# A change to a kernel

A Trainium2 kernel in Tile for eight cores. Each change is traced through the code before it is run; then its result is given, and at the end why.

## The inputs

From the reference program:

~~~python
kernel_name = 'mk_seq_preln_d1_jaxref_r8_15c86d'
~~~

The reference program's inputs, by name, type and shape, before any split over the cores:

~~~text
L0_attn_x: bfloat16 [32, 256, 128]
L0_attn_W_hg: bfloat16 [384, 128]
L0_attn_b_hg: bfloat16 [384]
L0_attn_W_out: bfloat16 [128, 192]
L0_attn_b_out: bfloat16 [128]
L0_attn_h0: bfloat16 [192]
L0_ffn_ln1_g: bfloat16 [128]
L0_ffn_ln1_b: bfloat16 [128]
L0_ffn_ln2_g: bfloat16 [128]
L0_ffn_ln2_b: bfloat16 [128]
L0_ffn_Wq: bfloat16 [128, 128]
L0_ffn_Wk: bfloat16 [128, 128]
L0_ffn_Wv: bfloat16 [128, 128]
L0_ffn_Wo: bfloat16 [128, 128]
L0_ffn_Wg: bfloat16 [128, 8]
L0_ffn_W1: bfloat16 [8, 128, 512]
L0_ffn_b1: bfloat16 [8, 512]
L0_ffn_W2: bfloat16 [8, 512, 128]
L0_ffn_b2: bfloat16 [8, 128]
~~~

## The kernel

This version passes the check below.

~~~python
import math
from concourse import mybir
F32 = mybir.dt.float32
F16 = mybir.dt.float16
BF = mybir.dt.bfloat16
U16 = mybir.dt.uint16
ACT = mybir.ActivationFunctionType
ALU = mybir.AluOpType
AX = mybir.AxisListType
EPS = 1e-5
NS = 4
SC = 1.0 / math.sqrt(8.0)
def input_shard_spec():
    ax = ("core_a", "core_b", "hbm")
    return {"L0_attn_x": (ax, None, None), "L0_ffn_W1": (ax, None, None), "L0_ffn_b1": (ax, None)}
LAT = {"PE": 0.18, "ACT": 0.18, "DVE": 0.12, "POOL": 0.15}
TARDY = 0.04
class Plan:
    def __init__(self, slots):
        self.free = dict.fromkeys(LAT, 0.4)
        self.slots = {k: [0.0] * n for k, n in slots.items()}
        self.ev = {}
        self.live = []
    def add(self, prio, gen):
        self.live.append([prio, gen, 0.0, next(gen)])
    def ready(self, item):
        _, _, clock, r = item
        t = clock if r.dep is None else 0.0
        for d in r.dep or ():
            if d not in self.ev:
                return None
            t = max(t, self.ev[d])
        for a in r.acq:
            if not self.slots[a]:
                return None
            t = max(t, min(self.slots[a]))
        best = None
        for e, dur in r.on:
            st = max(t, self.free[e])
            if best is None or st + dur < best[1]:
                best = (st, st + dur, e, dur)
        return best
    def run(self):
        while self.live:
            pick = None
            for item in self.live:
                b = self.ready(item)
                if b is not None and (pick is None or b[0] + TARDY * item[0] < pick[0]):
                    pick = (b[0] + TARDY * item[0], item, b)
            _, item, (st, _, e, dur) = pick
            r = item[3]
            for a in r.acq:
                self.slots[a].remove(min(self.slots[a]))
            end = st + (r.real or dur)
            self.free[e] = end
            done = end + LAT[e]
            for a in r.rel:
                self.slots[a].append(done)
            for k in r.ev:
                self.ev[k] = done
            item[2] = done
            try:
                item[3] = item[1].send(e)
            except StopIteration:
                self.live.remove(item)
class R:
    def __init__(self, on, dur=None, dep=None, ev=(), acq=(), rel=(), real=None):
        self.on = [(on, dur)] if isinstance(on, str) else on
        self.dep, self.ev, self.real = dep, ev, real
        self.acq, self.rel = acq, rel
def kernel(tc, ins, outs):
    nc = tc.nc
    ins = {k: v[:] for k, v in ins.items()}
    x = ins["L0_attn_x"]
    out = outs[0][:]
    V, S, G, T = nc.vector, nc.scalar, nc.gpsimd, nc.tensor
    with (
        tc.sbuf_pool(name="cst", bufs=1) as cst,
        tc.sbuf_pool(name="wk", bufs=2) as wk,
        tc.sbuf_pool(name="pp", bufs=4) as pp,
        tc.psum_pool(name="big", bufs=2) as big,
        tc.psum_pool(name="pa", bufs=2) as pa,
        tc.psum_pool(name="pcp", bufs=1) as pcp,
        tc.psum_pool(name="pst", bufs=1) as pst,
    ):
        xs = [cst.tile([128, 2, 128], BF, name=f"x{s}") for s in range(NS)]
        whg = cst.tile([96, 4, 128], BF, name="whg")
        bhg = cst.tile([96, 4], BF, name="bhg")
        h0 = cst.tile([96, 2], BF, name="h0")
        wout = cst.tile([128, 192], BF, name="wout")
        vecs = cst.tile([128, 4], BF, name="vecs")
        wq4 = cst.tile([128, 4, 128], BF, name="wq4")
        wg = cst.tile([128, 8], BF, name="wg")
        w1 = cst.tile([128, 512], BF, name="w1")
        b1 = cst.tile([1, 512], BF, name="b1")
        b2 = cst.tile([8, 128], BF, name="b2")
        w2 = cst.tile([128, 8, 4, 128], BF, name="w2")
        woT = cst.tile([97, 2, 128], BF, name="woT")
        nc.sync.dma_start(out=xs[0][:], in_=x[0].rearrange("(p j) d -> p j d", j=2))
        nc.scalar.dma_start(out=whg[:], in_=ins["L0_attn_W_hg"].rearrange("(c p) d -> p c d", p=96))
        S.preload_act_table(ACT.Exp)
        with nc.allow_non_contiguous_dma("tiny vectors"):
            nc.sync.dma_start(out=bhg[:], in_=ins["L0_attn_b_hg"].rearrange("(c p) -> p c", p=96))
            nc.sync.dma_start(out=xs[1][:], in_=x[1].rearrange("(p j) d -> p j d", j=2))
            nc.sync.dma_start(out=h0[:], in_=ins["L0_attn_h0"].rearrange("(c p) -> p c", p=96))
            nc.sync.dma_start(out=wout[:], in_=ins["L0_attn_W_out"])
            nc.sync.dma_start(out=woT[96:97, 1, :], in_=ins["L0_attn_b_out"].unsqueeze(0))
            for s in range(2, NS):
                nc.sync.dma_start(out=xs[s][:], in_=x[s].rearrange("(p j) d -> p j d", j=2))
            for i, n in enumerate(["L0_ffn_ln1_g", "L0_ffn_ln1_b", "L0_ffn_ln2_g", "L0_ffn_ln2_b"]):
                nc.sync.dma_start(out=vecs[:, i : i + 1], in_=ins[n].unsqueeze(1))
        for i, n in enumerate("qkvo"):
            nc.sync.dma_start(out=wq4[:, i, :], in_=ins["L0_ffn_W" + n])
        nc.sync.dma_start(out=w1[:], in_=ins["L0_ffn_W1"][0])
        nc.sync.dma_start(out=b1[:], in_=ins["L0_ffn_b1"])
        nc.sync.dma_start(out=wg[:], in_=ins["L0_ffn_Wg"])
        nc.sync.dma_start(out=b2[:], in_=ins["L0_ffn_b2"])
        nc.sync.dma_start(out=w2[:], in_=ins["L0_ffn_W2"].rearrange("e (p c) d -> p e c d", c=4))
        nhalf = cst.tile([128, 2], F32, name="nhalf")
        mq = cst.tile([96, 1], F32, name="mq")
        idf = cst.tile([128, 128], F32, name="idf")
        ident = cst.tile([128, 128], F16, name="ident")
        identb = cst.tile([128, 128], BF, name="identb")
        n1 = [cst.tile([128, 2, 128], F16, name=f"n1_{i}") for i in range(NS)]
        n2 = [cst.tile([128, 2, 128], F32, name=f"n2_{i}") for i in range(NS)]
        vaug = [cst.tile([128, 2, 16, 9], F16, name=f"vaug{i}") for i in range(NS)]
        hs = [cst.tile([97, 2, 256], F16, name=f"hs{i}") for i in range(NS)]
        qk = [cst.tile([128, 2, 256], F16, name=f"qk{i}") for i in range(NS)]
        qm = [cst.tile([128, 4, 256], F16, name=f"qm{i}") for i in range(NS)]
        x1s = [cst.tile([128, 2, 128], F32, name=f"x1_{i}") for i in range(NS)]
        x2s = [cst.tile([128, 2, 128], F32, name=f"x2_{i}") for i in range(NS)]
        mTs = [cst.tile([128, 2, 128], F16, name=f"mT{i}") for i in range(NS)]
        wts = [cst.tile([128, 2, 8], F32, name=f"wts{i}") for i in range(NS)]
        acs = [cst.tile([128, 2, 128], F32, name=f"ac{i}") for i in range(NS)]
        vecf = cst.tile([128, 4], F32, name="vecf")
        hm = cst.tile([128, 4], F32, name="hm")
        iota8 = cst.tile([128, 2, 8], F32, name="iota8")
        e127 = cst.tile([1, 128], F16, name="e127")
        um = cst.tile([128, 128], F32, name="um")
        A = cst.tile([128, 128], F16, name="A")
        A32 = cst.tile([128, 128], F32, name="A32")
        wg32 = cst.tile([128, 8], F32, name="wg32")
        w1m = cst.tile([128, 4, 128], F16, name="w1m")
        w1f = cst.tile([128, 8, 4, 128], F16, name="w1f")
        wgf = cst.tile([128, 8], F32, name="wgf")
        whc = cst.tile([96, 4, 128], F16, name="whc")
        whT = cst.tile([128, 4, 96], F16, name="whT")
        h0s = cst.tile([96, 2], F32, name="h0s")
        th0 = cst.tile([96, 2], F32, name="th0")
        yo = cst.tile([128, NS, 256], BF, name="yo")
        every = cst.tile([128, NS, 8, 256], BF, name="every")
        def cp(eng, o, i):
            if eng == "ACT":
                S.copy(o, i)
            elif eng == "POOL":
                G.tensor_copy(o, i)
            else:
                V.tensor_copy(o, i)
        plan = Plan({"pa": 2, "pst": 1, "pcp": 1, "big": 2, "pp": 4, "h1": 4})
        plan.ev.update({("x", 0): 2.4, "whg": 3.3, ("x", 1): 3.9, "h0": 4.2, "wout": 4.6, ("x", 2): 5.6, ("x", 3): 6.0,
                        "vecs": 7.4, ("w", 0): 8.0, ("w", 1): 8.3, ("w", 2): 8.7, ("w", 3): 9.0, "w1": 9.4, "b1": 9.8,
                        "wg": 10.2, "b2": 10.5, "w2": 14.5})
        def prep_pool():
            yield R("POOL", 0.03)
            G.memset(nhalf[:], -0.5)
            yield R("POOL", 0.03)
            G.memset(mq[:], -0.25)
            yield R("POOL", 0.15)
            G.memset(idf[:], 0.0)
            yield R("POOL", 0.03, ev=["one0"])
            G.memset(n1[0][:, :, 127:128], 1.0)
            yield R("POOL", 0.5, ev=["idf"])
            G.affine_select(out=idf[:], in_=idf[:], compare_op=ALU.not_equal, fill=1.0, base=0,
                            pattern=[[-1, 128]], channel_multiplier=1)
            yield R("POOL", 0.23, ev=["ident"])
            G.tensor_copy(ident[:], idf[:])
            yield R("POOL", 0.23, ev=["identb"])
            G.tensor_copy(identb[:], idf[:])
            yield R("POOL", 0.2, ev=["woTz"])
            G.memset(woT[96:97, 0, :], 0.0)
            for i in range(NS):
                if i:
                    yield R("POOL", 0.03, ev=[("n1one", i)])
                    G.memset(n1[i][:, :, 127:128], 1.0)
                yield R("POOL", 0.46, ev=[("hsone", i)])
                G.memset(hs[i][96:97, :, :], 1.0)
                yield R("POOL", 0.15, ev=[("vone", i)])
                G.memset(vaug[i][:, :, :, 8:9], 1.0)
                yield R("POOL", 0.03, ev=[("n2one", i)])
                G.memset(n2[i][:, :, 127:128], 1.0)
        def prep_gru():
            for c in (2, 3, 0, 1):
                yield R("DVE", 0.16, dep=["whg"])
                V.tensor_scalar(whc[:, c, 0:127], whg[:, c, 0:127], whg[:, c, 127:128], 2.0 if c < 2 else 1.0,
                                ALU.subtract, ALU.mult)
            yield R("DVE", 0.14, ev=["whc"])
            V.tensor_copy(whc[:, 2:4, 127], bhg[:, 2:4])
            V.tensor_scalar(whc[:, 0:2, 127], bhg[:, 0:2], 2.0, 1.0, ALU.mult, ALU.add)
            yield R("PE", 0.32, dep=["whc", "ident"], acq=["pst"])
            pt = pst.tile([128, 4, 96], F16, name="pt", tag="pst")
            for c in range(4):
                T.transpose(pt[:, c, :], whc[:, c, :], ident[0:96, 0:96])
            yield R("ACT", 0.37, ev=["whT"], rel=["pst"])
            S.copy(whT[:], pt[:])
        def prep_out():
            yield R("PE", 0.21, dep=["wout", "identb"], acq=["pst"])
            pt2 = pst.tile([96, 2, 128], BF, name="pt2", tag="pst")
            for c in range(2):
                T.transpose(pt2[:, c, :], wout[:, 96 * c : 96 * c + 96], identb[:])
            yield R("ACT", 0.26, ev=["woT"], rel=["pst"])
            S.mul(woT[0:96], pt2[:], 0.25)
        def prep_h0():
            yield R("ACT", 0.1, dep=["h0"])
            S.activation(th0[:], h0[:], ACT.Tanh, scale=0.5)
            yield R("DVE", 0.2, ev=["h0s"])
            V.scalar_tensor_tensor(h0s[:], h0[:], 2.0, th0[:], ALU.mult, ALU.max)
            V.tensor_scalar(h0s[:], h0s[:], 1.0, 2.0, ALU.add, ALU.mult)
        def prep_vec():
            yield R("DVE", 0.2, dep=["idf"], ev=["hm"])
            V.reduce_sum(hm[:], idf[:].rearrange("p (r j d) -> p j r d", r=4, j=4), axis=AX.XY)
            yield R("DVE", 0.07, dep=["vecs"], ev=["vecf"])
            V.tensor_copy(vecf[:], vecs[:])
        def prep_moe():
            yield R("POOL", 0.15, dep=["w1"])
            G.iota(iota8[:], pattern=[[0, 2], [1, 8]], base=0, channel_multiplier=0, allow_small_or_imprecise_dtypes=True)
            yield R("POOL", 0.25)
            G.memset(e127[:], 0.0)
            G.memset(e127[:, 127:128], 1.0)
            yield R("POOL", 0.3)
            G.affine_select(out=um[:], in_=idf[:], compare_op=ALU.not_equal, fill=-1.0, base=-127,
                            pattern=[[0, 128]], channel_multiplier=1)
            yield R("DVE", 0.27)
            V.tensor_scalar(A32[:], um[:], vecf[:, 2:3], None, ALU.mult)
            V.tensor_copy(A32[:, 127:128], vecf[:, 3:4])
            yield R("POOL", 0.23, ev=["A"])
            G.tensor_copy(A[:], A32[:])
            yield R("PE", 0.86, dep=["A", "b1"], acq=["pst"])
            pw = pst.tile([128, 512], F32, name="pw", tag="pst")
            T.matmul(pw[:], lhsT=A[:], rhs=w1[:], start=True, stop=False)
            T.matmul(pw[:], lhsT=e127[:], rhs=b1[:], start=False, stop=True)
            e = yield R([("ACT", 0.43), ("DVE", 0.6)], rel=["pst"], ev=["w1m"])
            cp(e, w1m[:].rearrange("d c p -> d p c"), pw[:].rearrange("d (p c) -> d p c", c=4))
        def prep_moe2():
            yield R("POOL", 1.0, dep=["w1m"], ev=["w1f"])
            with tc.collective(replica_groups=[list(range(8))], shared_outs=[w1f[:]], sems=1) as cc:
                (recv,) = cc.sems
                inc = cc.remote_dma_broadcast_einops(w1f[:], w1m[:], remote_sem=recv, repeat="R p c f -> S p R c f")
                cc.wait_inc(recv, inc, acquire=[w1f[:]])
            yield R("POOL", 0.13, dep=["w1f", "wg"])
            G.tensor_copy(wg32[:], wg[:])
            yield R("PE", 0.06, acq=["pst"])
            pw = pst.tile([128, 8], F32, name="pwg", tag="pst")
            T.matmul(pw[:], lhsT=A32[:], rhs=wg32[:], start=True, stop=True)
            yield R("DVE", 0.07, rel=["pst"], ev=["wgf"])
            V.tensor_copy(wgf[:], pw[:])
        def stats(src, name):
            st = wk.tile([128, 2, 6], F32, name=f"st{name}")
            mv = wk.tile([128, 2, 2], F32, name=f"mv{name}")
            for j in range(2):
                V.bn_stats(st[:, j, :], src[:, j, :])
            for j in range(2):
                V.bn_aggr(mv[:, j, :], st[:, j, :])
            return mv
        def ev2(act, dve):
            return [("ACT", act), ("DVE", dve)]
        def front(s):
            yield R("DVE", 0.65, dep=[("x", s)])
            mv = stats(xs[s], "a")
            rs = wk.tile([128, 2], F32, name="rsa")
            V.tensor_scalar(rs[:], mv[:, :, 1], EPS, None, ALU.add)
            yield R("POOL", 0.66)
            G.tensor_tensor(rs[:], rs[:], nhalf[:], ALU.pow)
            yield R("DVE", 0.45)
            for j in range(2):
                V.tensor_scalar(n1[s][:, j, 0:127], xs[s][:, j, 0:127], mv[:, j, 0:1], rs[:, j : j + 1],
                                ALU.subtract, ALU.mult)
            yield R("PE", 0.21, acq=["pa"])
            pn = pa.tile([128, 2, 128], F16, name="pn", tag="pa")
            for j in range(2):
                T.transpose(pn[:, j, :], n1[s][:, j, :], ident[:])
            e = yield R(ev2(0.26, 0.33), rel=["pa"], ev=[("nT", s)])
            nT = wk.tile([128, 128, 2], F16, name="nT")
            cp(e, nT[:].rearrange("d p j -> d j p"), pn[:])
            nTf = nT[:].rearrange("d p j -> d (p j)")
            yield R("PE", 0.43, dep=[("nT", s), "whT"], acq=["pa"], ev=[("hgg", s)])
            hgg = pa.tile([96, 2, 256], F32, name="hgg", tag="pa")
            for c in range(2):
                T.matmul(hgg[:, c, :], lhsT=whT[:, 2 + c, :], rhs=nTf, start=True, stop=True)
            yield R("ACT", 0.48, dep=[("hgg", s)], rel=["pa"], ev=[("tg", s)])
            tg = wk.tile([96, 2, 256], F16, name="tg")
            S.activation(tg[:], hgg[:], ACT.Tanh, scale=0.5)
            yield R("PE", 0.43, dep=[("hgg", s)], acq=["pa"], ev=[("hgh", s)])
            hgh = pa.tile([96, 2, 256], F32, name="hgh", tag="pa")
            for c in range(2):
                T.matmul(hgh[:, c, :], lhsT=whT[:, c, :], rhs=nTf, start=True, stop=True)
            yield R("ACT", 0.57, ev=[("th", s)])
            th = wk.tile([96, 2, 256], F16, name="th")
            S.activation(th[:], hgh[:], ACT.Tanh, scale=0.25, bias=mq[:])
            yield R("DVE", 0.2, dep=[("tg", s)])
            z2 = wk.tile([96, 2, 256], F16, name="z2")
            V.tensor_scalar(z2[:], tg[:], 1.0, None, ALU.add)
            yield R("DVE", 0.2, dep=[("tg", s)])
            ca = wk.tile([96, 2, 256], F16, name="ca")
            V.tensor_scalar(ca[:], tg[:], -0.5, 0.5, ALU.mult, ALU.add)
            yield R("DVE", 0.6, dep=[("th", s)], rel=["pa"])
            u = wk.tile([96, 2, 256], F16, name="u")
            V.scalar_tensor_tensor(u[:], th[:], 1.0, hgh[:], ALU.add, ALU.max)
            yield R("DVE", 0.34)
            cb = wk.tile([96, 2, 256], F16, name="cb")
            V.tensor_mul(cb[:], u[:], z2[:])
            for c in range(2):
                yield R("DVE", 0.65, dep=["h0s", ("hsone", s), ("th", s)], ev=[("hs", s, c)])
                V.tensor_tensor_scan(hs[s][0:96, c, :], ca[:, c, :], cb[:, c, :], h0s[:, c : c + 1], ALU.mult, ALU.add)
            yield R("PE", 0.43, acq=["pa"], dep=["woT", "woTz", ("hs", s, 1)])
            py = pa.tile([128, 2, 128], F32, name="py", tag="pa")
            for j in range(2):
                T.matmul(py[:, j, :], lhsT=hs[s][:, 0, j::2], rhs=woT[:, 0, :], start=True, stop=False)
                T.matmul(py[:, j, :], lhsT=hs[s][:, 1, j::2], rhs=woT[:, 1, :], start=False, stop=True)
            yield R("DVE", 0.34, rel=["pa"])
            x1 = x1s[s]
            V.tensor_add(x1[:], py[:], xs[s][:])
            yield R("DVE", 0.65)
            mv = stats(x1, "b")
            r2 = wk.tile([128, 2], F32, name="r2")
            V.tensor_scalar(r2[:], mv[:, :, 1], 1.0 + EPS, EPS * EPS, ALU.mult, ALU.add)
            yield R("POOL", 0.66)
            G.tensor_tensor(r2[:], r2[:], nhalf[:], ALU.pow)
            mvs[s] = mv
            plan.add(20 + s, residual(s))
            yield R("DVE", 0.51)
            nh = wk.tile([128, 2, 128], F16, name="nh")
            for j in range(2):
                V.tensor_scalar(nh[:, j, :], x1[:, j, :], mv[:, j, 0:1], r2[:, j : j + 1], ALU.subtract, ALU.mult)
            yield R("PE", 0.21, acq=["pa"])
            ph = pa.tile([128, 2, 128], F16, name="ph", tag="pa")
            for j in range(2):
                T.transpose(ph[:, j, :], nh[:, j, :], ident[:])
            yield R("DVE", 0.32, rel=["pa"], ev=[("hT", s)])
            hT = wk.tile([128, 2, 128], F16, name="hT")
            V.tensor_scalar(hT[:], ph[:], vecf[:, 0:1], vecf[:, 1:2], ALU.mult, ALU.add)
            hTf = hT[:].rearrange("d j p -> d (j p)")
            yield R("PE", 0.43, acq=["pa"], dep=[("hT", s), ("w", 0), ("w", 1)], ev=[("pq", s)])
            pq = pa.tile([128, 2, 256], F32, name="pq", tag="pa")
            T.matmul(pq[:, 0, :], lhsT=wq4[:, 0, :], rhs=hTf, start=True, stop=True)
            T.matmul(pq[:, 1, :], lhsT=wq4[:, 1, :], rhs=hTf, start=True, stop=True)
            e = yield R(ev2(0.43, 0.6), rel=["pa"], ev=[("qk", s)])
            cp(e, qk[s][:], pq[:])
            yield R("PE", 0.21, acq=["pa"], dep=[("pq", s), ("w", 2)], ev=[("pv", s)])
            pv = pa.tile([128, 2, 128], F32, name="pv", tag="pa")
            for j in range(2):
                T.matmul(pv[:, j, :], lhsT=hT[:, j, :], rhs=wq4[:, 2, :], start=True, stop=True)
            for j in range(4):
                yield R("DVE", 0.2, dep=[("qk", s)], ev=[("qm", s, j)])
                V.tensor_scalar(qm[s][:, j, :], qk[s][:, 0, :], hm[:, j : j + 1], None, ALU.mult)
                if j == 0:
                    e = yield R(ev2(0.26, 0.33), rel=["pa"], ev=[("vaug", s)], dep=[("pv", s), ("vone", s)])
                    cp(e, vaug[s][:, :, :, 0:8], pv[:].rearrange("p j (h d) -> p j h d", d=8))
        mvs = {}
        def residual(s):
            mv = mvs[s]
            yield R("POOL", 0.2, dep=[("hT", s)])
            r1 = wk.tile([128, 2], F32, name="r1")
            G.tensor_scalar(r1[:], mv[:, :, 1], 1.0, EPS, ALU.mult, ALU.add)
            yield R("POOL", 0.66)
            G.tensor_tensor(r1[:], r1[:], nhalf[:], ALU.pow)
            for j in range(2):
                yield R("POOL", 0.76, ev=[("x2", s, j)])
                G.tensor_scalar(x2s[s][:, j, :], x1s[s][:, j, :], mv[:, j, 0:1], r1[:, j : j + 1], ALU.subtract, ALU.mult)
        pcs, scs, ps = {}, {}, {}
        def heads(hp):
            return [(hp % 4) + 8 * (hp // 4), (hp % 4) + 8 * (hp // 4) + 4]
        def scores(s):
            for hp in range(8):
                yield R("PE", 0.5, acq=["big"], dep=[("qm", s, hp % 4)], ev=[("sc", s, hp)])
                sc = scs[s, hp] = big.tile([128, 2, 2, 256], F32, name="sc", tag="big")
                for kt in range(2):
                    for i, h in enumerate(heads(hp)):
                        r, j = h // 4, h % 4
                        T.matmul(sc[:, i, kt, :], lhsT=qk[s][32 * r : 32 * r + 32, 1, 128 * kt : 128 * kt + 128],
                                 rhs=qm[s][32 * r : 32 * r + 32, j, :], start=True, stop=True)
        def exps(s):
            for hp in range(8):
                yield R("ACT", 0.904, acq=["pp"], rel=["big"], dep=[("sc", s, hp)], ev=[("p", s, hp)])
                p = ps[s, hp] = pp.tile([128, 2, 2, 256], BF, name="p")
                S.activation(p[:], scs[s, hp][:], ACT.Exp, scale=SC)
        def pvs(s):
            for hp in range(8):
                yield R("PE", 0.3, acq=["pcp"] if hp == 0 else [], rel=["pp"], dep=[("p", s, hp), ("vaug", s)], ev=[("pc", s, hp)])
                if hp == 0:
                    pcs[s] = pcp.tile([128, 2, 16, 9], F32, name="pc", tag="pcp")
                p = ps[s, hp]
                for i, h in enumerate(heads(hp)):
                    for qt in range(2):
                        for kt in range(2):
                            T.matmul(pcs[s][:, qt, h, :], lhsT=p[:, i, kt, 128 * qt : 128 * qt + 128],
                                     rhs=vaug[s][:, kt, h, :], start=(kt == 0), stop=(kt == 1))
        def post(s):
            yield R("DVE", 0.1, dep=[("pc", s, 7)])
            pc = pcs[s]
            rec = wk.tile([128, 2, 16], F32, name="rec")
            V.reciprocal(rec[:], pc[:, :, :, 8])
            yield R("DVE", 0.36, rel=["pcp"])
            cx = wk.tile([128, 2, 16, 8], F16, name="cx")
            V.tensor_tensor(cx[:], pc[:, :, :, 0:8], rec[:].unsqueeze(3).to_broadcast([128, 2, 16, 8]), ALU.mult)
            yield R("PE", 0.21, acq=["pst"])
            pcT = pst.tile([128, 2, 128], F16, name="pcT", tag="pst")
            for j in range(2):
                T.transpose(pcT[:, j, :], cx[:, j].rearrange("p h d -> p (h d)"), ident[:])
            yield R("DVE", 0.33, rel=["pst"])
            cT = wk.tile([128, 2, 128], F16, name="cT")
            V.tensor_copy(cT[:], pcT[:])
            yield R("PE", 0.21, acq=["pst"], ev=[("po", s)])
            po = pst.tile([128, 2, 128], F32, name="po", tag="pst")
            for j in range(2):
                T.matmul(po[:, j, :], lhsT=cT[:, j, :], rhs=wq4[:, 3, :], start=True, stop=True)
            yield R("DVE", 0.34, rel=["pst"], dep=[("po", s), ("x2", s, 1)])
            x3 = wk.tile([128, 2, 128], F32, name="x3")
            V.tensor_add(x3[:], po[:], x2s[s][:])
            yield R("DVE", 0.65)
            mv = stats(x3, "c")
            rs = wk.tile([128, 2], F32, name="rsc")
            V.tensor_scalar(rs[:], mv[:, :, 1], EPS, None, ALU.add)
            yield R("POOL", 0.66, ev=[("rsc", s)])
            G.tensor_tensor(rs[:], rs[:], nhalf[:], ALU.pow)
            yield R("DVE", 0.51, dep=[("rsc", s), ("n2one", s)], ev=[("n2", s)])
            for j in range(2):
                V.tensor_scalar(n2[s][:, j, 0:127], x3[:, j, 0:127], mv[:, j, 0:1], rs[:, j : j + 1],
                                ALU.subtract, ALU.mult)
            yield R("POOL", 0.55, dep=[("rsc", s)], ev=[("ac", s)])
            G.tensor_tensor(acs[s][:], x3[:], x1s[s][:], ALU.add)
            yield R("PE", 0.45, acq=["pst"], dep=[("n2", s)])
            pm = pst.tile([128, 2, 128], F32, name="pm", tag="pst")
            for j in range(2):
                T.transpose(pm[:, j, :], n2[s][:, j, :], idf[:])
            yield R("DVE", 0.33, rel=["pst"], ev=[("n2T", s)])
            n2T = wk.tile([128, 2, 128], F32, name="n2T")
            V.tensor_copy(n2T[:], pm[:])
            yield R("POOL", 0.33, ev=[("mT", s)], dep=[("n2T", s)])
            G.tensor_copy(mTs[s][:], n2T[:])
            yield R("PE", 0.1, acq=["pst"], dep=[("n2T", s), "wgf"])
            pl = pst.tile([128, 2, 8], F32, name="pl", tag="pst")
            for j in range(2):
                T.matmul(pl[:, j, :], lhsT=n2T[:, j, :], rhs=wgf[:], start=True, stop=True)
            yield R("DVE", 0.07, rel=["pst"])
            lg = wk.tile([128, 2, 8], F32, name="lg")
            V.tensor_copy(lg[:], pl[:])
            yield R("DVE", 0.45, ev=[("dl", s)])
            mx = wk.tile([128, 2, 8], F32, name="mx")
            ix = wk.tile([128, 2, 8], U16, name="ix")
            for j in range(2):
                V.max(mx[:, j, :], lg[:, j, :])
            dl = wk.tile([128, 2], F32, name="dl")
            V.tensor_sub(dl[:], mx[:, :, 0], mx[:, :, 1])
            for j in range(2):
                V.max_index(ix[:, j, :], mx[:, j, :], lg[:, j, :])
            yield R("ACT", 0.1, ev=[("tw", s)])
            tw = wk.tile([128, 2], F32, name="tw")
            S.activation(tw[:], dl[:], ACT.Tanh, scale=0.5)
            yield R("DVE", 0.22, dep=[("dl", s)])
            ixf = wk.tile([128, 2, 2], F32, name="ixf")
            V.tensor_copy(ixf[:], ix[:, :, 0:2])
            m1 = wk.tile([128, 2, 8], F32, name="m1")
            m2 = wk.tile([128, 2, 8], F32, name="m2")
            V.tensor_tensor(m1[:], iota8[:], ixf[:, :, 0:1].to_broadcast([128, 2, 8]), ALU.is_equal)
            V.tensor_tensor(m2[:], iota8[:], ixf[:, :, 1:2].to_broadcast([128, 2, 8]), ALU.is_equal)
            yield R("DVE", 0.45, dep=[("tw", s)])
            w12 = wk.tile([128, 2, 2], F32, name="w12")
            V.tensor_scalar(w12[:, :, 0], tw[:], 0.5, 0.5, ALU.mult, ALU.add)
            V.tensor_scalar(w12[:, :, 1], tw[:], -0.5, 0.5, ALU.mult, ALU.add)
            V.tensor_mul(m1[:], m1[:], w12[:, :, 0:1].to_broadcast([128, 2, 8]))
            V.tensor_mul(m2[:], m2[:], w12[:, :, 1:2].to_broadcast([128, 2, 8]))
            V.tensor_add(wts[s][:], m1[:], m2[:])
            wh = wk.tile([128, 2, 8], F16, name="wh")
            V.tensor_copy(wh[:], wts[s][:])
            yield R("PE", 0.2, acq=["pst"])
            pwt = pst.tile([8, 2, 128], F16, name="pwt", tag="pst")
            for j in range(2):
                T.transpose(pwt[:, j, :], wh[:, j, :], ident[:])
            yield R("DVE", 0.33, rel=["pst"], ev=[("wT", s)])
            wT = wk.tile([8, 2, 128], F16, name="wT")
            V.tensor_copy(wT[:], pwt[:])
            yield R("PE", 0.21, acq=["pst"], dep=[("wT", s), "b2"], ev=[("pb", s)])
            pb = pst.tile([128, 2, 128], F32, name="pb", tag="pst")
            for j in range(2):
                T.matmul(pb[:, j, :], lhsT=wT[:, j, :], rhs=b2[:], start=True, stop=True)
            yield R("DVE", 0.34, rel=["pst"], ev=[("acb", s)], dep=[("pb", s), ("ac", s)])
            V.tensor_add(acs[s][:], pb[:], acs[s][:])
        phs, h1s, ys = {}, {}, {}
        def moe1(s):
            for e in range(8):
                yield R("PE", 0.53, acq=["big"], dep=[("mT", s), "w1f", ("p", NS - 1, 7)], ev=[("h", s, e)])
                ph1 = phs[s, e] = big.tile([128, 4, 256], F32, name="ph1", tag="big")
                for c in range(4):
                    T.matmul(ph1[:, c, :], lhsT=w1f[:, e, c, :], rhs=mTs[s][:].rearrange("d j p -> d (j p)"),
                             start=True, stop=True)
        def gelu(s):
            for e in range(8):
                yield R("ACT", 0.904, acq=["h1"], rel=["big"], dep=[("h", s, e)], ev=[("g", s, e)])
                h1 = h1s[s, e] = pp.tile([128, 4, 256], F16, name="h1")
                S.activation(h1[:], phs[s, e][:], ACT.Gelu_apprx_tanh)
        def moe2(s):
            for e in range(8):
                yield R("PE", 0.54, acq=["pa"], rel=["h1"], dep=[("g", s, e), "w2"], ev=[("y", s, e)])
                h1 = h1s[s, e]
                y2 = ys[s, e] = pa.tile([128, 2, 128], F32, name="y2", tag="pa")
                for j in range(2):
                    for c in range(4):
                        T.matmul(y2[:, j, :], lhsT=h1[:, c, 128 * j : 128 * j + 128], rhs=w2[:, e, c, :],
                                 start=(c == 0), stop=(c == 3))
        def combine(s):
            for e in range(8):
                ac, y2 = acs[s], None
                yield R("DVE", 0.52, rel=["pa"], dep=[("y", s, e), ("acb", s)], ev=[("o", s, e)])
                y2 = ys[s, e]
                for j in range(2):
                    dst = yo[:, s, 128 * j : 128 * j + 128] if e == 7 else ac[:, j, :]
                    V.scalar_tensor_tensor(dst, y2[:, j, :], wts[s][:, j, e : e + 1], ac[:, j, :], ALU.mult, ALU.add)
            yield R("POOL", 1.0)
            with tc.collective(replica_groups=[list(range(8))], shared_outs=[every[:, s]], sems=1) as cc:
                (recv,) = cc.sems
                inc = cc.remote_dma_broadcast_einops(every[:, s], yo[:, s, :], remote_sem=recv, repeat="R p f -> S p R f")
                cc.wait_inc(recv, inc, acquire=[every[:, s]])
            nc.sync.dma_start(out=out.rearrange("(r s) (p j) d -> s p r (j d)", s=NS, j=2)[s], in_=every[:, s])
        plan.add(0, prep_pool())
        plan.add(0, prep_gru())
        plan.add(1, prep_out())
        plan.add(1, prep_h0())
        plan.add(2, prep_vec())
        for s in range(NS):
            plan.add(s, front(s))
            plan.add(s - 8, scores(s))
            plan.add(s - 9, exps(s))
            plan.add(s - 7, pvs(s))
            plan.add(4 * s, post(s))
            plan.add(s + 1, moe1(s))
            plan.add(s, gelu(s))
            plan.add(s, moe2(s))
            plan.add(s, combine(s))
        plan.add(6, prep_moe())
        plan.add(6, prep_moe2())
        E = mybir.EngineType
        with tc.manual_schedule(engines={E.PE, E.Activation, E.DVE, E.Pool}):
            plan.run()
~~~

## The check

Each version is built for the chip and then run in the instruction-level simulator with its race detector on. The run must end, and the outputs must be finite and agree with the reference within bounds. A version can fail by a data race, a semaphore race, a deadlock, NaN or inf, wrong values, a read of memory that it has not written, or a refusal by the build. The simulator fills memory that was never written with NaN and refuses most reads of bytes that still belong to an earlier tile. Tile gives a tile its slot at its first write; tiles of one tag take their slots in the order in which the code first writes them, while other ready work may be reordered; a deadlock over slots is found when the kernel is built.

## Change 1, to the kernel above

~~~diff
--- before.py
+++ after.py
@@ -15,6 +15,11 @@
     return {"L0_attn_x": (ax, None, None), "L0_ffn_W1": (ax, None, None), "L0_ffn_b1": (ax, None)}
 LAT = {"PE": 0.18, "ACT": 0.18, "DVE": 0.12, "POOL": 0.15}
 TARDY = 0.04
+PRI = {"pool": -6.2, "gru": -4.6, "wout": 25.7, "h0": -6.5, "vec": -6.7, "w1": -3.7, "gather": 12.9, "front": [-6.7,
+       3.0, 4.0, 3.6], "scores": [7.2, 6.2, 9.7, 2.0], "exps": [8.7, 2.6, 16.7, 12.0], "pvs": [8.2, 7.2, 10.7,
+       7.1], "post": [1.5, 6.9, 1.4, 7.1], "moe1": [6.2, 12.5, 19.6, 19.8], "gelu": [-0.6, 27.1, 7.7, -7.2],
+       "moe2": [2.8, 20.3, 21.8, 20.0], "combine": [-0.9, 1.3, -2.9, 5.2], "residual": [-5.9, 12.9, 23.8,
+       13.2]}
 class Plan:
     def __init__(self, slots):
         self.free = dict.fromkeys(LAT, 0.4)
@@ -76,7 +81,7 @@
     V, S, G, T = nc.vector, nc.scalar, nc.gpsimd, nc.tensor
     with (
         tc.sbuf_pool(name="cst", bufs=1) as cst,
-        tc.sbuf_pool(name="wk", bufs=2) as wk,
+        tc.sbuf_pool(name="wk", bufs=4) as wk,
         tc.sbuf_pool(name="pp", bufs=4) as pp,
         tc.psum_pool(name="big", bufs=2) as big,
         tc.psum_pool(name="pa", bufs=2) as pa,
@@ -157,17 +162,20 @@
             else:
                 V.tensor_copy(o, i)
         plan = Plan({"pa": 2, "pst": 1, "pcp": 1, "big": 2, "pp": 4, "h1": 4})
-        plan.ev.update({("x", 0): 2.4, "whg": 3.3, ("x", 1): 3.9, "h0": 4.2, "wout": 4.6, ("x", 2): 5.6, ("x", 3): 6.0,
+        plan.ev.update({("sc", -1, 7): 0.0, ("p", -1, 7): 0.0, ("pc", -1, 7): 0.0, ("h", -1, 7): 0.0, ("y", -1, 7): 0.0,
+                        ("g", -1, 7): 0.0, ("x", 0): 2.4, "whg": 3.3, ("x", 1): 3.9, "h0": 4.2, "wout": 4.6, ("x", 2): 5.6, ("x", 3): 6.0,
                         "vecs": 7.4, ("w", 0): 8.0, ("w", 1): 8.3, ("w", 2): 8.7, ("w", 3): 9.0, "w1": 9.4, "b1": 9.8,
                         "wg": 10.2, "b2": 10.5, "w2": 14.5})
+        def VG(eng):
+            return V if eng == "DVE" else G
         def prep_pool():
-            yield R("POOL", 0.03)
+            yield R("POOL", 0.03, ev=["nhalf"])
             G.memset(nhalf[:], -0.5)
-            yield R("POOL", 0.03)
+            yield R("POOL", 0.03, ev=["mq"])
             G.memset(mq[:], -0.25)
             yield R("POOL", 0.15)
             G.memset(idf[:], 0.0)
-            yield R("POOL", 0.03, ev=["one0"])
+            yield R("POOL", 0.03, ev=[("n1one", 0)])
             G.memset(n1[0][:, :, 127:128], 1.0)
             yield R("POOL", 0.5, ev=["idf"])
             G.affine_select(out=idf[:], in_=idf[:], compare_op=ALU.not_equal, fill=1.0, base=0,
@@ -221,7 +229,7 @@
             yield R("DVE", 0.07, dep=["vecs"], ev=["vecf"])
             V.tensor_copy(vecf[:], vecs[:])
         def prep_moe():
-            yield R("POOL", 0.15, dep=["w1"])
+            yield R("POOL", 0.15, dep=["w1", "idf", "vecf"], ev=["iota"])
             G.iota(iota8[:], pattern=[[0, 2], [1, 8]], base=0, channel_multiplier=0, allow_small_or_imprecise_dtypes=True)
             yield R("POOL", 0.25)
             G.memset(e127[:], 0.0)
@@ -264,17 +272,17 @@
         def ev2(act, dve):
             return [("ACT", act), ("DVE", dve)]
         def front(s):
-            yield R("DVE", 0.65, dep=[("x", s)])
+            yield R("DVE", 0.65, dep=[("x", s), "nhalf"])
             mv = stats(xs[s], "a")
             rs = wk.tile([128, 2], F32, name="rsa")
             V.tensor_scalar(rs[:], mv[:, :, 1], EPS, None, ALU.add)
             yield R("POOL", 0.66)
             G.tensor_tensor(rs[:], rs[:], nhalf[:], ALU.pow)
-            yield R("DVE", 0.45)
+            yield R("DVE", 0.45, ev=[("n1", s)])
             for j in range(2):
                 V.tensor_scalar(n1[s][:, j, 0:127], xs[s][:, j, 0:127], mv[:, j, 0:1], rs[:, j : j + 1],
                                 ALU.subtract, ALU.mult)
-            yield R("PE", 0.21, acq=["pa"])
+            yield R("PE", 0.21, acq=["pa"], dep=[("n1", s), ("n1one", s), "ident"])
             pn = pa.tile([128, 2, 128], F16, name="pn", tag="pa")
             for j in range(2):
                 T.transpose(pn[:, j, :], n1[s][:, j, :], ident[:])
@@ -293,23 +301,23 @@
             hgh = pa.tile([96, 2, 256], F32, name="hgh", tag="pa")
             for c in range(2):
                 T.matmul(hgh[:, c, :], lhsT=whT[:, c, :], rhs=nTf, start=True, stop=True)
-            yield R("ACT", 0.57, ev=[("th", s)])
+            yield R("ACT", 0.57, ev=[("th", s)], dep=[("hgh", s), "mq"])
             th = wk.tile([96, 2, 256], F16, name="th")
             S.activation(th[:], hgh[:], ACT.Tanh, scale=0.25, bias=mq[:])
-            yield R("DVE", 0.2, dep=[("tg", s)])
+            e = yield R([("DVE", 0.2), ("POOL", 0.52)], dep=[("tg", s)], ev=[("z2", s)])
             z2 = wk.tile([96, 2, 256], F16, name="z2")
-            V.tensor_scalar(z2[:], tg[:], 1.0, None, ALU.add)
-            yield R("DVE", 0.2, dep=[("tg", s)])
+            VG(e).tensor_scalar(z2[:], tg[:], 1.0, 1.0, ALU.mult, ALU.add)
+            e = yield R([("DVE", 0.2), ("POOL", 0.52)], dep=[("tg", s)], ev=[("ca", s)])
             ca = wk.tile([96, 2, 256], F16, name="ca")
-            V.tensor_scalar(ca[:], tg[:], -0.5, 0.5, ALU.mult, ALU.add)
-            yield R("DVE", 0.6, dep=[("th", s)], rel=["pa"])
+            VG(e).tensor_scalar(ca[:], tg[:], -0.5, 0.5, ALU.mult, ALU.add)
+            yield R("DVE", 0.6, dep=[("th", s)], rel=["pa"], ev=[("u", s)])
             u = wk.tile([96, 2, 256], F16, name="u")
             V.scalar_tensor_tensor(u[:], th[:], 1.0, hgh[:], ALU.add, ALU.max)
-            yield R("DVE", 0.34)
+            yield R("DVE", 0.34, dep=[("u", s), ("z2", s)], ev=[("cb", s)])
             cb = wk.tile([96, 2, 256], F16, name="cb")
             V.tensor_mul(cb[:], u[:], z2[:])
             for c in range(2):
-                yield R("DVE", 0.65, dep=["h0s", ("hsone", s), ("th", s)], ev=[("hs", s, c)])
+                yield R("DVE", 0.65, dep=["h0s", ("hsone", s), ("cb", s), ("ca", s)], ev=[("hs", s, c)])
                 V.tensor_tensor_scan(hs[s][0:96, c, :], ca[:, c, :], cb[:, c, :], h0s[:, c : c + 1], ALU.mult, ALU.add)
             yield R("PE", 0.43, acq=["pa"], dep=["woT", "woTz", ("hs", s, 1)])
             py = pa.tile([128, 2, 128], F32, name="py", tag="pa")
@@ -326,16 +334,16 @@
             yield R("POOL", 0.66)
             G.tensor_tensor(r2[:], r2[:], nhalf[:], ALU.pow)
             mvs[s] = mv
-            plan.add(20 + s, residual(s))
+            plan.add(PRI["residual"][s], residual(s))
             yield R("DVE", 0.51)
             nh = wk.tile([128, 2, 128], F16, name="nh")
             for j in range(2):
                 V.tensor_scalar(nh[:, j, :], x1[:, j, :], mv[:, j, 0:1], r2[:, j : j + 1], ALU.subtract, ALU.mult)
-            yield R("PE", 0.21, acq=["pa"])
+            yield R("PE", 0.21, acq=["pa"], ev=[("ph", s)])
             ph = pa.tile([128, 2, 128], F16, name="ph", tag="pa")
             for j in range(2):
                 T.transpose(ph[:, j, :], nh[:, j, :], ident[:])
-            yield R("DVE", 0.32, rel=["pa"], ev=[("hT", s)])
+            yield R("DVE", 0.32, rel=["pa"], ev=[("hT", s)], dep=[("ph", s), "vecf"])
             hT = wk.tile([128, 2, 128], F16, name="hT")
             V.tensor_scalar(hT[:], ph[:], vecf[:, 0:1], vecf[:, 1:2], ALU.mult, ALU.add)
             hTf = hT[:].rearrange("d j p -> d (j p)")
@@ -350,28 +358,35 @@
             for j in range(2):
                 T.matmul(pv[:, j, :], lhsT=hT[:, j, :], rhs=wq4[:, 2, :], start=True, stop=True)
             for j in range(4):
-                yield R("DVE", 0.2, dep=[("qk", s)], ev=[("qm", s, j)])
-                V.tensor_scalar(qm[s][:, j, :], qk[s][:, 0, :], hm[:, j : j + 1], None, ALU.mult)
+                e = yield R([("DVE", 0.2), ("POOL", 0.4)], dep=[("qk", s), "hm"], ev=[("qm", s, j)])
+                if e == "DVE":
+                    V.tensor_scalar(qm[s][:, j, :], qk[s][:, 0, :], hm[:, j : j + 1], None, ALU.mult)
+                else:
+                    G.tensor_scalar(qm[s][:, j, :], qk[s][:, 0, :], hm[:, j : j + 1], 1.0, ALU.mult, ALU.mult)
                 if j == 0:
                     e = yield R(ev2(0.26, 0.33), rel=["pa"], ev=[("vaug", s)], dep=[("pv", s), ("vone", s)])
                     cp(e, vaug[s][:, :, :, 0:8], pv[:].rearrange("p j (h d) -> p j h d", d=8))
         mvs = {}
         def residual(s):
             mv = mvs[s]
-            yield R("POOL", 0.2, dep=[("hT", s)])
+            yield R("POOL", 0.16, dep=[("ph", s)])
             r1 = wk.tile([128, 2], F32, name="r1")
+            nb = wk.tile([128, 2], F32, name="nb")
             G.tensor_scalar(r1[:], mv[:, :, 1], 1.0, EPS, ALU.mult, ALU.add)
             yield R("POOL", 0.66)
             G.tensor_tensor(r1[:], r1[:], nhalf[:], ALU.pow)
-            for j in range(2):
-                yield R("POOL", 0.76, ev=[("x2", s, j)])
-                G.tensor_scalar(x2s[s][:, j, :], x1s[s][:, j, :], mv[:, j, 0:1], r1[:, j : j + 1], ALU.subtract, ALU.mult)
+            yield R("POOL", 0.2)
+            G.tensor_tensor(nb[:], mv[:, :, 0], r1[:], ALU.mult)
+            G.tensor_scalar(nb[:], nb[:], -1.0, 0.0, ALU.mult, ALU.add)
+            for j in range(2):
+                yield R("POOL", 0.28, ev=[("x2", s, j)])
+                G.tensor_scalar(x2s[s][:, j, :], x1s[s][:, j, :], r1[:, j : j + 1], nb[:, j : j + 1], ALU.mult, ALU.add)
         pcs, scs, ps = {}, {}, {}
         def heads(hp):
             return [(hp % 4) + 8 * (hp // 4), (hp % 4) + 8 * (hp // 4) + 4]
         def scores(s):
             for hp in range(8):
-                yield R("PE", 0.5, acq=["big"], dep=[("qm", s, hp % 4)], ev=[("sc", s, hp)])
+                yield R("PE", 0.5, acq=["big"], dep=[("qm", s, hp % 4), ("sc", s, hp - 1) if hp else ("sc", s - 1, 7)], ev=[("sc", s, hp)])
                 sc = scs[s, hp] = big.tile([128, 2, 2, 256], F32, name="sc", tag="big")
                 for kt in range(2):
                     for i, h in enumerate(heads(hp)):
@@ -380,12 +395,12 @@
                                  rhs=qm[s][32 * r : 32 * r + 32, j, :], start=True, stop=True)
         def exps(s):
             for hp in range(8):
-                yield R("ACT", 0.904, acq=["pp"], rel=["big"], dep=[("sc", s, hp)], ev=[("p", s, hp)])
+                yield R("ACT", 0.904, acq=["pp"], rel=["big"], dep=[("sc", s, hp), ("p", s, hp - 1) if hp else ("p", s - 1, 7)], ev=[("p", s, hp)])
                 p = ps[s, hp] = pp.tile([128, 2, 2, 256], BF, name="p")
                 S.activation(p[:], scs[s, hp][:], ACT.Exp, scale=SC)
         def pvs(s):
             for hp in range(8):
-                yield R("PE", 0.3, acq=["pcp"] if hp == 0 else [], rel=["pp"], dep=[("p", s, hp), ("vaug", s)], ev=[("pc", s, hp)])
+                yield R("PE", 0.3, acq=["pcp"] if hp == 0 else [], rel=["pp"], dep=[("p", s, hp), ("vaug", s), ("pc", s - 1, 7)], ev=[("pc", s, hp)])
                 if hp == 0:
                     pcs[s] = pcp.tile([128, 2, 16, 9], F32, name="pc", tag="pcp")
                 p = ps[s, hp]
@@ -456,7 +471,7 @@
             yield R("ACT", 0.1, ev=[("tw", s)])
             tw = wk.tile([128, 2], F32, name="tw")
             S.activation(tw[:], dl[:], ACT.Tanh, scale=0.5)
-            yield R("DVE", 0.22, dep=[("dl", s)])
+            yield R("DVE", 0.22, dep=[("dl", s), "iota"])
             ixf = wk.tile([128, 2, 2], F32, name="ixf")
             V.tensor_copy(ixf[:], ix[:, :, 0:2])
             m1 = wk.tile([128, 2, 8], F32, name="m1")
@@ -488,19 +503,19 @@
         phs, h1s, ys = {}, {}, {}
         def moe1(s):
             for e in range(8):
-                yield R("PE", 0.53, acq=["big"], dep=[("mT", s), "w1f", ("p", NS - 1, 7)], ev=[("h", s, e)])
+                yield R("PE", 0.53, acq=["big"], dep=[("mT", s), "w1f", ("p", NS - 1, 7), ("h", s - 1, 7)], ev=[("h", s, e)])
                 ph1 = phs[s, e] = big.tile([128, 4, 256], F32, name="ph1", tag="big")
                 for c in range(4):
                     T.matmul(ph1[:, c, :], lhsT=w1f[:, e, c, :], rhs=mTs[s][:].rearrange("d j p -> d (j p)"),
                              start=True, stop=True)
         def gelu(s):
             for e in range(8):
-                yield R("ACT", 0.904, acq=["h1"], rel=["big"], dep=[("h", s, e)], ev=[("g", s, e)])
+                yield R("ACT", 0.904, acq=["h1"], rel=["big"], dep=[("h", s, e), ("g", s - 1, 7)], ev=[("g", s, e)])
                 h1 = h1s[s, e] = pp.tile([128, 4, 256], F16, name="h1")
                 S.activation(h1[:], phs[s, e][:], ACT.Gelu_apprx_tanh)
         def moe2(s):
             for e in range(8):
-                yield R("PE", 0.54, acq=["pa"], rel=["h1"], dep=[("g", s, e), "w2"], ev=[("y", s, e)])
+                yield R("PE", 0.54, acq=["pa"], rel=["h1"], dep=[("g", s, e), "w2", ("y", s - 1, 7)], ev=[("y", s, e)])
                 h1 = h1s[s, e]
                 y2 = ys[s, e] = pa.tile([128, 2, 128], F32, name="y2", tag="pa")
                 for j in range(2):
@@ -521,23 +536,23 @@
                 inc = cc.remote_dma_broadcast_einops(every[:, s], yo[:, s, :], remote_sem=recv, repeat="R p f -> S p R f")
                 cc.wait_inc(recv, inc, acquire=[every[:, s]])
             nc.sync.dma_start(out=out.rearrange("(r s) (p j) d -> s p r (j d)", s=NS, j=2)[s], in_=every[:, s])
-        plan.add(0, prep_pool())
-        plan.add(0, prep_gru())
-        plan.add(1, prep_out())
-        plan.add(1, prep_h0())
-        plan.add(2, prep_vec())
+        plan.add(PRI["pool"], prep_pool())
+        plan.add(PRI["gru"], prep_gru())
+        plan.add(PRI["wout"], prep_out())
+        plan.add(PRI["h0"], prep_h0())
+        plan.add(PRI["vec"], prep_vec())
         for s in range(NS):
-            plan.add(s, front(s))
-            plan.add(s - 8, scores(s))
-            plan.add(s - 9, exps(s))
-            plan.add(s - 7, pvs(s))
-            plan.add(4 * s, post(s))
-            plan.add(s + 1, moe1(s))
-            plan.add(s, gelu(s))
-            plan.add(s, moe2(s))
-            plan.add(s, combine(s))
-        plan.add(6, prep_moe())
-        plan.add(6, prep_moe2())
+            plan.add(PRI["front"][s], front(s))
+            plan.add(PRI["scores"][s], scores(s))
+            plan.add(PRI["exps"][s], exps(s))
+            plan.add(PRI["pvs"][s], pvs(s))
+            plan.add(PRI["post"][s], post(s))
+            plan.add(PRI["moe1"][s], moe1(s))
+            plan.add(PRI["gelu"][s], gelu(s))
+            plan.add(PRI["moe2"][s], moe2(s))
+            plan.add(PRI["combine"][s], combine(s))
+        plan.add(PRI["w1"], prep_moe())
+        plan.add(PRI["gather"], prep_moe2())
         E = mybir.EngineType
         with tc.manual_schedule(engines={E.PE, E.Activation, E.DVE, E.Pool}):
             plan.run()
~~~

### Trace

1. Hunks in order.
- `PRI` table: one number per generator, four-long lists for `s` 0 to 3.
- `wk` goes from `bufs=2` to `bufs=4`.
- Six seed events with index -1 are added, with helper `VG`.
- `prep_pool` and `prep_moe`: new events `nhalf`, `mq`, `("n1one", 0)`, `iota`, and deps on `idf`, `vecf`.
- `front`: more deps. `z2`, `ca` and `qm` may run on Pool.
- `residual`: new tile `nb`, and x2 computed as scale plus bias.
- `scores`, `exps`, `pvs`, `moe1`, `gelu`, `moe2`: chain deps from `s-1` to `s`.
- `plan.add` calls take `PRI` values.

2. Space with four `wk` buffers. The large per-partition tags are tg, th, z2, ca, u, cb, x3 and n2T at 1024 bytes (8 KiB), and nT, nh, hT, cx, cT and wT at 512 (3 KiB). Small ones add about 1 KiB, so one set is near 12 KiB and four near 48 KiB. `pp` holds `p` and `h1`, 4 × 2048 each, 16 KiB. `cst` is led by `every` at 16 KiB, with `w2`, `w1f` and `qm` at 8 KiB each, and comes to about 90 KiB. The total is near 155 KiB, far below the roughly 208 KiB the Trainium skill gives as usable per partition. PSUM is unchanged: `big` two tiles of 4 KiB (4 banks), `pa` 2, `pcp` 1, `pst` 1, which makes 8.

3. Does any `wk` tag run out of slots under the new order? Each name is made once per `s`: `mva`, `mvb` and `mvc` are separate tags, as are `rsa`, `rsc`, `r1`, `r2` and `nb`. With NS = 4 and four buffers, no slot is reused. Arbitrary interleaving of the four fronts cannot make a `wk` tile wait on another.

4. With large priority shifts, can a reader be emitted before its writer? `ready` returns None while any name in `dep` is missing from `ev`, and names are added only when the writer is picked. The code after a yield is emitted in the `send` that follows the pick, so a present name means emitted code. Unless seeded, that is: seeds stand for DMAs issued above `plan`, or for index -1.
- n1: `front` starts on `nhalf`, so the pow reads written bytes. The transpose waits on `("n1one", s)` and `ident`. For s = 0 the name comes from the renamed `one0` yield, for 1 to 3 from the loop.
- th: `dep=[("hgh", s), "mq"]` covers the bias.
- cb: `("u", s), ("z2", s)`. The scan waits on `("cb", s), ("ca", s)`, `h0s`, `hsone`.
- py: `woT`, `woTz`, `("hs", s, 1)`. The c = 0 scan precedes c = 1 in the same generator.
- hT: `vecf`. qm: `hm`. `prep_moe`: `idf` before `um` and `vecf` before `A32`; `A` is emitted before the matmul.
- post: `iota` before `m1`; `wgf`, `b2`, `n2one` and x2 are named. `ident` was already required in `front`.
- moe: `w1f`, `mT`, and `acb`, which follows `wts`.
No reader is left without its name or one that implies it.

5. `residual` reads `mvs[s]` in its first `next`, which `plan.add` performs. The line `mvs[s] = mv` stands before `plan.add(PRI["residual"][s], residual(s))`, so the key exists. It appends to `live` after the pick loop has ended.

6. Arithmetic of x2. Before: (x1 − mean)·r1. Now nb = mean·r1, then nb·(−1) + 0, then x1·r1 + nb. All of it is F32 and equal up to rounding. z2 becomes tg·1 + 1, the same. The Pool form of `qm` is qk·hm·1, also the same.

7. Operand legality on Pool. `tg`, `qk`, `hm`, `mv`, `x1s` and `nb` are SBUF tiles; `hgg`, `hgh` and `pv` in PSUM stay with ACT or DVE, so the ban on GpSimd touching PSUM is kept. `tensor_scalar` on Pool with two immediates or two pointers already occurs in `residual`. The pointer `hm[:, j:j+1]` with 1.0 mixes the two kinds, both scalars F32. Partitions start at 0 in every new Pool op. The Trainium skill warns that consecutive Pool instructions do not order different cores, yet each new Pool op reads the partitions it writes (nb to nb, r1 to x2), so every core consumes its own rows.

8. Can `Plan` stall? Chains by hand.
- `sc(0,0)`: seed `("sc", -1, 7)`. A middle trip, `sc(2,0)`, waits for `sc(1,7)`; `p(2,0)` waits for `p(1,7)`. So `big` slots are always taken in the order exps drains them. The last, `p(3,7)`, needs a `pp` slot freed by `pc(3,3)`.
- `pc(1,0)` needs `pcp`, freed by `cx` in `post(0)`, which needs only `pc(0,7)` and DVE.
- `moe1` waits for `("p", NS-1, 7)`, so no `ph1` takes `big` while scores remain. Then `h(s-1,7)`, `g(s-1,7)` and `y(s-1,7)` order the moe tags.

9. Could `y2` hold both `pa` slots while a front needs one? `y(0,0)` follows `p(3,7)`, which follows `pc(3,3)`, which follows `("vaug", 3)`, the last `pa` release of that front; fronts 0 to 2 closed likewise. `y2` waits for `acb`, whose `post` uses only `pst`. Within a front each `pa` tile is released before the next is requested. `hgh` is held until u, which needs only ACT, DVE and Pool work.

10. `pst`, one slot: each holder's release needs no second slot. `po` also waits for `("x2", s, 1)`, made on Pool after `ph`, without PSUM.

11. Is a cycle possible in the hardware queues? Emission follows `ev` and slot releases, so every wait points to earlier emitted work. `pa` releases may come out of order across fronts; slots come from a free pool and the emitted release precedes the acquirer. Exact slot choice under `manual_schedule` is not printed, which leaves a small doubt.

12. Collectives: the four `every[:, s]` gathers and the `w1f` gather have separate destinations. All eight cores emit the same order, since `Plan` uses no core-dependent value. Each collective here takes its own `recv` from `cc.sems`, and none of these lines changed.

13. PSUM groups: in `pvs` each start/stop pair stays adjacent, and in `moe2` the j groups run one after another, so no group's clear falls inside another.

14. Weighing: no certain fault was found. The riskiest access is the scan over `ca` and `cb` once `z2` and `ca` can run on Pool; it closes with `dep=["h0s", ("hsone", s), ("cb", s), ("ca", s)]`. The remaining risk is slot order in `pa` under the shuffled priorities. The forecast is a pass.

Verdict before the run: it passes the check (chance of passing: 86 in 100).

### Result

The version passed the check.

## Why change 1 passed

A near version produced NaN or inf:

~~~text
concourse.bass_interp.WorkerFailure: Worker process crashed during simulation: 1 (exit code 1), 2 (exit code 1), 3 (exit code 1), 4 (exit code 1), 5 (exit code 1), 6 (exit code 1), 7 (exit code 1), 8 (exit code 1)
Worker 1 raised bass_rust.NonfiniteError: pn_373 has 256 nan elements, 0.78125%
(The other workers' errors are in this exception's `raised`, and on stderr.)
~~~

From that version to this one (the hunks that bear on the fault; 11 others are left out):

~~~diff
--- before.py
+++ after.py
@@ -16,9 +16,9 @@
 LAT = {"PE": 0.18, "ACT": 0.18, "DVE": 0.12, "POOL": 0.15}
 TARDY = 0.04
-PRI = {"pool": 16.1, "gru": -7.9, "wout": -0.8, "h0": -1.7, "vec": -8.0, "w1": -2.2, "gather": -9.5, "front": [-3.5,
-       3.0, 7.0, 3.6], "scores": [6.2, 3.1, 6.2, 9.3], "exps": [-0.6, 3.9, 7.2, 3.4], "pvs": [10.0, 4.7, 11.6,
-       10.7], "post": [9.8, 8.6, 7.8, 11.2], "moe1": [19.4, 11.2, 10.3, 28.0], "gelu": [21.9, 6.2, 28.5,
-       -5.6], "moe2": [23.7, 13.7, 21.6, 29.5], "combine": [-6.4, 7.7, 14.7, 2.6], "residual": [-3.4, 2.0,
-       11.9, 25.4]}
+PRI = {"pool": -6.2, "gru": -4.6, "wout": 25.7, "h0": -6.5, "vec": -6.7, "w1": -3.7, "gather": 12.9, "front": [-6.7,
+       3.0, 4.0, 3.6], "scores": [7.2, 6.2, 9.7, 2.0], "exps": [8.7, 2.6, 16.7, 12.0], "pvs": [8.2, 7.2, 10.7,
+       7.1], "post": [1.5, 6.9, 1.4, 7.1], "moe1": [6.2, 12.5, 19.6, 19.8], "gelu": [-0.6, 27.1, 7.7, -7.2],
+       "moe2": [2.8, 20.3, 21.8, 20.0], "combine": [-0.9, 1.3, -2.9, 5.2], "residual": [-5.9, 12.9, 23.8,
+       13.2]}
 class Plan:
     def __init__(self, slots):
@@ -163,15 +163,18 @@
                 V.tensor_copy(o, i)
         plan = Plan({"pa": 2, "pst": 1, "pcp": 1, "big": 2, "pp": 4, "h1": 4})
-        plan.ev.update({("x", 0): 2.4, "whg": 3.3, ("x", 1): 3.9, "h0": 4.2, "wout": 4.6, ("x", 2): 5.6, ("x", 3): 6.0,
+        plan.ev.update({("sc", -1, 7): 0.0, ("p", -1, 7): 0.0, ("pc", -1, 7): 0.0, ("h", -1, 7): 0.0, ("y", -1, 7): 0.0,
+                        ("g", -1, 7): 0.0, ("x", 0): 2.4, "whg": 3.3, ("x", 1): 3.9, "h0": 4.2, "wout": 4.6, ("x", 2): 5.6, ("x", 3): 6.0,
                         "vecs": 7.4, ("w", 0): 8.0, ("w", 1): 8.3, ("w", 2): 8.7, ("w", 3): 9.0, "w1": 9.4, "b1": 9.8,
                         "wg": 10.2, "b2": 10.5, "w2": 14.5})
+        def VG(eng):
+            return V if eng == "DVE" else G
         def prep_pool():
-            yield R("POOL", 0.03)
+            yield R("POOL", 0.03, ev=["nhalf"])
             G.memset(nhalf[:], -0.5)
-            yield R("POOL", 0.03)
+            yield R("POOL", 0.03, ev=["mq"])
             G.memset(mq[:], -0.25)
             yield R("POOL", 0.15)
             G.memset(idf[:], 0.0)
-            yield R("POOL", 0.03, ev=["one0"])
+            yield R("POOL", 0.03, ev=[("n1one", 0)])
             G.memset(n1[0][:, :, 127:128], 1.0)
             yield R("POOL", 0.5, ev=["idf"])
@@ -276,9 +279,9 @@
             yield R("POOL", 0.66)
             G.tensor_tensor(rs[:], rs[:], nhalf[:], ALU.pow)
-            yield R("DVE", 0.45)
+            yield R("DVE", 0.45, ev=[("n1", s)])
             for j in range(2):
                 V.tensor_scalar(n1[s][:, j, 0:127], xs[s][:, j, 0:127], mv[:, j, 0:1], rs[:, j : j + 1],
                                 ALU.subtract, ALU.mult)
-            yield R("PE", 0.21, acq=["pa"])
+            yield R("PE", 0.21, acq=["pa"], dep=[("n1", s), ("n1one", s), "ident"])
             pn = pa.tile([128, 2, 128], F16, name="pn", tag="pa")
             for j in range(2):
~~~

The place most likely to break is the constant column of `n1`. `V.tensor_scalar(n1[s][:, j, 0:127], ...)` leaves column 127 to `G.memset(n1[i][:, :, 127:128], 1.0)`, which sits in another generator, `prep_pool`. `Plan` emits an instruction when it is picked. A reader emitted before its writer has no write to depend on, and the simulator fills unwritten memory with NaN; the first holds because dependencies are taken from accesses traced earlier, the second is in the stated check.

In the near version the `pn` transpose had only `acq=["pa"]`. `("n1one", i)` was announced for i above 0 but not awaited there, and `"pool": 16.1` delayed `prep_pool` by 0.04 × 16.1 = 0.644 in the score. The message fits: `pn` has 128 × 2 × 128 = 32768 elements, and 256 of them, 0.78125%, is one transposed row, `n1` column 127 for both j. The message does not name s. It is likely 1 to 3, because the memset of `n1[0]` precedes `ident` in `prep_pool`, and the message gives no sign of an unwritten `ident`.

This version adds `dep=[("n1", s), ("n1one", s), "ident"]` and renames `one0` to `("n1one", 0)`. The order then holds for any `PRI`. The earlier passing kernel lacked this dep; its priorities (`plan.add(0, prep_pool())` against `plan.add(s, front(s))`) and its time estimates happened to emit the memsets first.

On a chip. No chip run of this version is shown, and a pass in the simulator leaves that open.

The trace in hindsight. The forecast was right. Step 4 decided it with "The transpose waits on `("n1one", s)` and `ident`".

Step 14, "The riskiest access is the scan", is false: `ca` and `cb` are emitted earlier in the same generator, so the scan cannot precede them. The riskier read was `n1` column 127, written by `prep_pool`.

Step 9, "`y2` waits for `acb`", is false: `moe2` waits for `("g", s, e)`, `"w2"` and `("y", s - 1, 7)`; `combine` waits for `acb`.

Step 10, "`po` also waits for `("x2", s, 1)`", is false: that dep is on the later DVE add into `x3`.

Neither slip opens a deadlock, since `post` acquires only `pst`, and the `ph` that x2 waits for is emitted before `post(s)` can start. The pass settles step 11's slot doubt for this order only.

To carry over. When a change reshuffles the priorities of a generator-driven emission order, check that every tile part written by one generator and read by another, constant columns included, has its event in the reader's `dep`, or is implied by another name there or by an earlier yield of the reader, since time estimates alone may have kept the writer first.
